# A change to a kernel

A Trainium2 kernel in raw Bass. Each change is traced through the code before it is run; then its result is given, and at the end why.

## The inputs

From the reference program:

~~~python
kernel_name = 'mk_seq_postln_d1_jaxref_r4_78abd4'
~~~

The reference program's inputs, by name, type and shape:

~~~text
L0_attn_x: float32 [8, 1024, 256]
L0_attn_c_attn_w: float32 [768, 256]
L0_attn_c_attn_b: float32 [768]
L0_attn_q2l_w: float32 [32, 16]
L0_attn_q2l_b: float32 [32]
L0_attn_kv2l_w: float32 [32, 16]
L0_attn_kv2l_b: float32 [32]
L0_attn_l2o_w: float32 [16, 32]
L0_attn_l2o_b: float32 [16]
L0_attn_wqk_w: float32 [32, 32]
L0_attn_wqk_b: float32 [32]
L0_attn_cproj_w: float32 [256, 256]
L0_attn_cproj_b: float32 [256]
L0_ffn_gate_w: float32 [256, 8]
L0_ffn_w1: float32 [8, 256, 512]
L0_ffn_b1: float32 [8, 512]
L0_ffn_ln1_g: float32 [8, 512]
L0_ffn_ln1_b: float32 [8, 512]
L0_ffn_w2: float32 [8, 512, 256]
L0_ffn_b2: float32 [8, 256]
L0_ffn_ln_g: float32 [256]
L0_ffn_ln_b: float32 [256]
~~~

## The kernel

This version passes the check below. Parts that the changes do not touch are left out, as marked.

~~~python
from contextlib import ExitStack
import numpy as np
import concourse.bass as bass
from concourse import mybir
F32, F32R, BF16 = mybir.dt.float32, mybir.dt.float32r, mybir.dt.bfloat16
I32, U32 = mybir.dt.int32, mybir.dt.uint32
ACT = mybir.ActivationFunctionType
ALU = mybir.AluOpType
AX_X = mybir.AxisListType.X
P = 128
B, T, C = 8, 1024, 256
NH, HD, L = 16, 16, 32
HG = P // L
GROUPS = NH // HG
KC = C // P
TB = T // P
HALF = 512
E, H = 8, 512
FC = H // P
TILES = B * TB
MAX_TILES = 2 * TILES + E
HALF_TILES = MAX_TILES // 2
CG = 4
BF16_BITS = ("mask", "before", "ones")
EPS = 1e-5
NEG = -1e30
STEPS = [(0, (0, 1)), (0, (2, 3)), (1, (0, 1)), (1, (2, 3)), (1, (4, 5)), (1, (6, 7))]
DIAG_STEPS = (0, 1, 4, 5)
UNITS = GROUPS * B
VW = HD + 1
def weight_phase(nc, dram, wts, consts, lat_dram):
    with ExitStack() as ctx:
        sb = lambda name, shape, dt=F32: ctx.enter_context(nc.sbuf_tensor(name, shape, dt))
        sem = lambda name: ctx.enter_context(nc.semaphore(name))
# ... lines 35 to 50 left out
        lat_ps = [ctx.enter_context(nc.psum_tensor(f"lat_ps{i}", [P, HALF], F32)) for i in range(4)]
        vo_ps = [ctx.enter_context(nc.psum_tensor(f"vo_ps{i}", [P, HALF], F32)) for i in range(2)]
        m_ps = ctx.enter_context(nc.psum_tensor("m_ps", [P, HALF], F32))
        b_ps = ctx.enter_context(nc.psum_tensor("b_ps", [P, HALF], F32))
# ... lines 55 to 57 left out
        block = ctx.enter_context(nc.Block())
# ... lines 59 to 64 left out
        def _(sp):
            for dst, name in loads:
                sp.dma_start(dst[:], dram[name]).then_inc(loaded, 16)
            sp.wait_ge(split, 1)
            for g in range(GROUPS):
                for i, src in enumerate((lat_hi, lat_lo)):
                    sp.dma_start(lat_dram[g, :, :, :, i, :],
                                 src[:, :, :, P * g:P * g + P].bitcast(F32)).then_inc(lat_kept, 16)
            sp.wait_ge(lat_kept, 16 * 2 * GROUPS)
        @block.tensor
        def _(pe):
            pe.wait_ge(loaded, 16 * len(loads))
            for i in range(2):
                last = nc.tensor.matmul(m_ps[:, 0:P], kv_bd[:, i, :], lo_bd[:, i, :], start=i == 0, stop=i == 1)
            last.then_inc(m_done, 1)
            for kc in range(KC):
                for side in range(2):
                    for i in range(2):
                        nc.tensor.matmul(lat_ps[2 * kc + side][:, 2 * P * i:2 * P * i + 2 * P],
                                         wn[:, 2 * side + i, P * kc:P * kc + P], bd_lat[:, side, :],
                                         start=True, stop=True)
            for side in range(2):
                for g in range(GROUPS):
                    nc.tensor.matmul(b_ps[:, GROUPS * side + g:GROUPS * side + g + 1],
                                     bd_lat[:, side, P * (g % 2):P * (g % 2) + P],
                                     b_cols[:, 2 * side + g // 2:2 * side + g // 2 + 1], start=True, stop=True)
            pe.wait_ge(m_copied, 1)
            for kc in range(KC):
                for i in range(2):
                    nc.tensor.matmul(vo_ps[kc][:, P * i:P * i + P], wn[:, 4 + i, P * kc:P * kc + P], vo_m[:],
                                     start=True, stop=True)
            for i in range(2):
                cols = slice(2 * P + P * i, 2 * P + P * i + P)
                nc.tensor.matmul(b_ps[:, cols], vo_m[:], bv_rep[:, i, :], start=True, stop=False)
                nc.tensor.matmul(b_ps[:, cols], lo_bd[:, 0, :], kvb_rep[:, 0, :], start=False, stop=False)
                last = nc.tensor.matmul(b_ps[:, cols], lo_bd[:, 1, :], kvb_rep[:, 1, :], start=False, stop=True)
            last.then_inc(folded, 1)
            pe.wait_ge(vo_b_ready, 1)
            for i in range(2):
                last = nc.tensor.matmul(m_ps[:, 0:C], vo_b[:, i, :], wts["cproj"][:, i, :], start=i == 0, stop=i == 1)
            last.then_inc(zb_done, 1)
        @block.vector
        def _(dve):
            dve.wait_ge(m_done, 1)
            nc.vector.tensor_copy(vo_m[:], m_ps[:, 0:P]).then_inc(m_copied, 1)
            nc.vector.tensor_scalar(wts["wqk"][:], wqk_raw[:], L ** -0.5, None, ALU.mult)
            nc.vector.tensor_scalar(wts["q_bias"][:], qb_raw[:], L ** -0.5, None, ALU.mult)
            dve.wait_ge(folded, 1)
            nc.vector.tensor_scalar(vo_b[:].rearrange("p i c -> p (i c)"), b_ps[:, 2 * P:4 * P], lo_b[:, 0:1], None,
                                    ALU.add).then_inc(vo_b_ready, 1)
            for kc in range(KC):
                for side in range(2):
                    nc.vector.tensor_copy(lat_hi[:, kc, side, :], lat_ps[2 * kc + side][:]).then_inc(hi_ready, 1)
                nc.vector.tensor_copy(wts["vo_hi"][:, kc, :], vo_ps[kc][:, 0:C]).then_inc(hi_ready, 1)
            dve.wait_ge(hi_ready, 3 * KC)
            for kc in range(KC):
                for side in range(2):
                    nc.vector.tensor_tensor(lat_lo[:, kc, side, :], lat_ps[2 * kc + side][:],
                                            lat_hi[:, kc, side, :].bitcast(F32), ALU.subtract)
                nc.vector.tensor_tensor(wts["vo_lo"][:, kc, :], vo_ps[kc][:, 0:C],
                                        wts["vo_hi"][:, kc, :].bitcast(F32), ALU.subtract)
            for side in range(2):
                nc.vector.tensor_scalar(wts["lat_bias"][:, side, :], b_ps[:, GROUPS * side:GROUPS * side + GROUPS],
                                        lat_b[:, side:side + 1], None, ALU.add)
            dve.wait_ge(zb_done, 1)
            nc.vector.tensor_tensor(wts["z_bias"][:], m_ps[:, 0:C], cproj_b[:], ALU.add).then_inc(split, 1)
            dve.wait_ge(split, 1)
PLACES = {
# ... lines 133 to 138 left out
def attention_phase(nc, dram, wts, consts, lat_dram, inv_dram, x1_dram, logits_dram):
    with ExitStack() as ctx:
        sb = lambda name, shape, dt=F32: ctx.enter_context(nc.sbuf_tensor(name, shape, dt))
        sem = lambda name: ctx.enter_context(nc.semaphore(name))
# ... lines 143 to 170 left out
        ring = [ctx.enter_context(nc.psum_tensor(f"ring{i}", [P, HALF], F32)) for i in range(4)]
        sc = [ctx.enter_context(nc.psum_tensor(f"scores_T{i}", [P, HALF], F32)) for i in range(3)]
        o_ps = ctx.enter_context(nc.psum_tensor("o_ps", [P, HALF], F32))
# ... lines 174 to 192 left out
        def step_blocks(s):
            c, pair = STEPS[s]
            blocks = [(kb, max(HALF * c, P * kb), HALF * (c + 1) - max(HALF * c, P * kb)) for kb in pair]
            return c, [(kb, q0, w, slice(HALF - w, HALF) if j == 0 else slice(HALF, HALF + w))
                       for j, (kb, q0, w) in enumerate(blocks)]
# ... lines 198 to 207 left out
            def put(name, *items):
                first, pace = PLACES[name]
                at.extend((first + pace * i, it) for i, it in enumerate(items))
# ... lines 211 to 244 left out
        RING = ("S", "U", "WQ", "MT", "C", "ZT", "G", "V")
# ... lines 246 to 261 left out
        block = ctx.enter_context(nc.Block())
# ... lines 263 to 328 left out
        def _(pe):
            for it in items:
# ... lines 331 to 407 left out
                elif kind == "MT":
                    pe.wait_ge(max_taken, 48 * n + 48)
                    nc.tensor.transpose(out[0:HG * TB, 0:P], neg_max[:, n % 2, :],
                                        consts["ident"][:]).then_inc(ring_full, 1)
                elif kind == "C":
                    tb = it[2]
                    if tb == 0:
                        pe.wait_ge(y_ready, 2 * n + 2)
                    for i in range(2):
                        last = nc.tensor.matmul(out[:, 0:C], y_T[:, i, P * tb:P * tb + P], wts["cproj"][:, i, :],
                                                start=i == 0, stop=i == 1)
                    last.then_inc(ring_full, 1)
                elif kind == "ZT":
                    tb = it[2]
                    pe.wait_ge(x1_ready, TB * n + tb + 1)
                    for kc in range(KC):
                        last = nc.tensor.transpose(out[:, P * kc:P * kc + P], z[:, tb, P * kc:P * kc + P],
                                                   consts["ident"][:])
                    last.then_inc(ring_full, 1)
                elif kind == "G":
                    tb = it[2]
                    pe.wait_ge(z_T_ready, TB * n + tb + 1)
                    for kc in range(KC):
                        last = nc.tensor.matmul(out[:, 0:E], z_T[:, tb % 2, P * kc:P * kc + P],
                                                wts["gate"][:, kc, :], start=kc == 0, stop=kc == KC - 1)
                    last.then_inc(ring_full, 1)
        @block.scalar
        def _(act):
            for it in items:
# ... lines 437 to 449 left out
                elif kind == "U":
                    side, part = it[2:]
                    act.wait_ge(ring_full, place + 1)
                    if part == 0 and n:
                        for signal in stacked[side]:
                            act.wait_ge(signal, 48 * n)
                    nc.scalar.activation(u[side][:, HALF * part:HALF * part + HALF], src[:], ACT.Identity,
                                         bias=wts["lat_bias"][:, side, n % GROUPS:n % GROUPS + 1]
# ... lines 458 to 463 left out
                elif kind == "KH":
                    cols = slice(HALF * it[2], HALF * it[2] + HALF)
                    act.wait_ge(rope_done[1], 2 * n + it[2] + 1)
                    nc.scalar.activation(hi[1][:, cols].bitcast(F32R), u[1][:, cols],
                                         ACT.Identity).then_inc(k_hi_ready, 1)
                elif kind == "MT":
                    act.wait_ge(ring_full, place + 1)
                    if n:
                        act.wait_ge(max_row, 64 * n)
                    nc.scalar.activation(max_hi[:], src[0:HG * TB, 0:P], ACT.Identity).then_inc(max_hi_ready, 1)
                elif kind == "OE":
                    c = it[2]
# ... lines 476 to 479 left out
                    if n == 0 and c == 0:
                        act.wait_ge(consts_set, 3)
                    nc.scalar.activation(o_sb[:, HALF * c:HALF * c + HALF], o_ps[:], ACT.Identity).then_inc(o_moved, 1)
                elif kind == "V":
                    i = it[2]
# ... lines 485 to 487 left out
                    nc.scalar.activation(v_ones[:, n % 2, 2 * i:2 * i + 2, :, 0:HD],
                                         src[:].rearrange("p (t h d) -> p t h d", t=2, h=NH),
                                         ACT.Identity).then_inc(v_ready, 1)
                elif kind == "ZT":
                    tb = it[2]
                    act.wait_ge(ring_full, place + 1)
                    if TB * n + tb >= 2:
                        act.wait_ge(logits_ready, TB * n + tb - 1)
                    nc.scalar.activation(z_T[:, tb % 2, :], src[:, 0:C], ACT.Identity).then_inc(z_T_ready, 1)
        @block.vector
        def _(dve):
            nc.vector.memset(v_ones[:], 1.0).then_inc(consts_set, 1)
            nc.vector.memset(o_ps[:], 0.0).then_inc(consts_set, 1)
            for it in items:
# ... lines 502 to 515 left out
                elif kind == "QL":
# ... lines 517 to 520 left out
                    nc.vector.scalar_tensor_tensor(out=u[0][:, cols].bitcast(F32R), in0=src[:],
                                                   scalar=wts["q_bias"][:, 0:1], in1=hi[0][:, cols],
                                                   op0=ALU.add, op1=ALU.subtract).then_inc(q_lo_ready, 1)
                elif kind == "KL":
                    part = it[2]
# ... lines 526 to 529 left out
                elif kind == "S":
# ... lines 531 to 534 left out
                    if qb >= 4 and part == 0:
                        nc.vector.tensor_reduce(neg_part[:, n % 2, col], src[:], AX_X, ALU.max,
                                                negate=True).then_inc(max_taken, 1)
                    else:
                        if part == 1:
# ... lines 540 to 553 left out
                elif kind == "C":
# ... lines 555 to 557 left out
                    if tb == 0:
                        dve.wait_ge(z_biased, n + 1)
                    nc.vector.tensor_tensor(z[:, tb, :], src[:, 0:C], z[:, tb, :], ALU.add).then_inc(z_ready, 1)
                    dve.wait_ge(z_ready, done)
                    nc.vector.bn_stats(z_stats[:, tb, :], z[:, tb, :]).then_inc(stats_ready, 1)
                    dve.wait_ge(stats_ready, done)
                    nc.vector.bn_aggr(z_mv[:, tb, :], z_stats[:, tb, :]).then_inc(mv_ready, 1)
                elif kind == "NX":
# ... lines 566 to 568 left out
                    nc.vector.tensor_scalar(z[:, tb, :], z[:, tb, :], z_mv[:, tb, 0:1], z_rstd[:, tb:tb + 1],
                                            ALU.subtract, ALU.mult).then_inc(x1_ready, 1)
                elif kind == "G":
                    tb = it[2]
                    dve.wait_ge(ring_full, place + 1)
                    if tb == 0 and n:
                        dve.wait_ge(logits_stored, 16 * n)
                    nc.vector.tensor_copy(logits[:, tb, :], src[:, 0:E]).then_inc(logits_ready, 1)
        @block.gpsimd
        def _(pool):
            nc.gpsimd.memset(half[:], -0.5).then_inc(half_set, 1)
            pool.wait_ge(half_set, 1)
            nc.gpsimd.memset(k_stack[3 * L:3 * L + 2, :, :, :].bitcast(F32), 1.0).then_inc(consts_set, 1)
            pool.wait_ge(consts_set, 3)
            zero = pool.to_reg(0.0)
            for it in items:
                kind, n = it[:2]
                if kind == "ROPE":
                    s, part, op = it[2:]
                    cols = slice(HALF * part, HALF * part + HALF)
                    done = 2 * n + part + 1
                    if op == 0:
                        pool.wait_ge(rot_loaded[s], 32 * n + 32)
                        nc.gpsimd.tensor_tensor(u[s][:, cols], u[s][:, cols], consts["cos"][:, cols],
                                                ALU.mult).then_inc(cos_done[s], 1)
                    elif op == 1:
                        nc.gpsimd.tensor_tensor(u_rot[s][:, cols], u_rot[s][:, cols], consts["sin"][:, cols],
                                                ALU.mult).then_inc(sin_done[s], 1)
                    else:
                        pool.wait_ge(cos_done[s], done)
                        pool.wait_ge(sin_done[s], done)
                        nc.gpsimd.tensor_tensor(u[s][:, cols], u[s][:, cols], u_rot[s][:, cols],
                                                ALU.add).then_inc(rope_done[s], 1)
                elif kind == "B":
                    s, h = it[2:]
                    if s in DIAG_STEPS:
                        w = step_blocks(s)[1][0][2]
                        pool.wait_ge(exp_done, 2 * (24 * n + HG * s + h + 1))
                        both = probs[:, s % 2, h, HALF - w:HALF + w].rearrange("p (j q) -> p j q", j=2)[:, :, 0:P]
                        nc.gpsimd.affine_select(both, both, [[0, 2], [1, P]], ALU.is_ge, zero, base=0,
                                                channel_multiplier=-1).then_inc(kept, 1)
                elif kind == "Y":
                    pool.wait_ge(inv_spread, 16 * n + 16)
                    pool.wait_ge(packed, 64 * n + 64)
                    pair = n % GROUPS // 2
                    nc.gpsimd.tensor_tensor(y_T[:, pair, :], y_T[:, pair, :], inv_rep[:], ALU.mult).then_inc(y_ready, 1)
                elif kind == "ZB":
                    pool.wait_ge(res_loaded, 16 * n + 16)
                    nc.gpsimd.tensor_tensor(z[:], z[:], wts["z_bias"][:].unsqueeze(1).to_broadcast([P, TB, C]),
                                            ALU.add).then_inc(z_biased, 1)
                elif kind == "NORM":
                    pool.wait_ge(mv_ready, TB * n + TB)
                    nc.gpsimd.tensor_scalar(z_ve[:], z_mv[:, :, 1], EPS, None, ALU.add).then_inc(ve_ready, 1)
                    pool.wait_ge(ve_ready, n + 1)
                    nc.gpsimd.tensor_tensor(z_rstd[:], z_ve[:], half[:], ALU.pow).then_inc(rstd_ready, 1)
def routing_phase(nc, dram, logits_dram, experts, routes, token_of_slot):
    with ExitStack() as ctx:
        sb = lambda name, shape, dt=F32: ctx.enter_context(nc.sbuf_tensor(name, shape, dt))
        sem = lambda name: ctx.enter_context(nc.semaphore(name))
# ... lines 628 to 634 left out
        before = sb("before", [P, P], BF16)
# ... lines 636 to 652 left out
        within_ps = ctx.enter_context(nc.psum_tensor("within_ps", [P, HALF], F32))
        count_ps = ctx.enter_context(nc.psum_tensor("count_ps", [P, HALF], F32))
        tok_ps = ctx.enter_context(nc.psum_tensor("tok_ps", [P, HALF], F32))
# ... lines 656 to 669 left out
        block = ctx.enter_context(nc.Block())
        @block.sync
        def _(sp):
            for dst, name in table_loads:
                sp.dma_start(dst[:], dram[name]).then_inc(tables, 16)
            sp.dma_start(logits[:], logits_dram.rearrange("b t p e -> p (b t) e")).then_inc(logits_loaded, 16)
            sp.dma_start(b_raw[:], dram["b12"]).then_inc(b_loaded, 16)
            for name in ("ln1_g", "ln1_b"):
                sp.dma_start(experts[name][:], dram[name]).then_inc(ln1_loaded, 16)
            sp.wait_ge(zero_set, 1)
            sp.dma_start(token_of_slot.rearrange("(p s) o -> p (s o)", p=P), zero_ids[:]).then_inc(zeroed, 16)
            for i, (w, e) in enumerate(parts):
                if i >= 2:
                    sp.wait_ge(w_lo_ready, i - 1)
                sp.dma_start(w_raw[i % 2][:], dram[w][:, e, :]).then_inc(w_loaded[i % 2], 16)
            sp.wait_ge(scattered, 16 * 2 * TILES)
            sp.dma_start(tok_rows[:], token_of_slot.rearrange("(a s p) o -> s a (p o)", a=2, p=P)).then_inc(
                tok_loaded, 16)
            sp.wait_ge(b_zeroed, 1)
            sp.wait_ge(b_split, 1)
            for i, part in enumerate((b_hi, b_lo)):
                sp.dma_start(experts["b"][i:i + 1].bitcast(F32), part[:].bitcast(F32)).then_inc(b_kept, 16)
            sp.wait_ge(b_kept, 32)
            sp.wait_ge(ln1_loaded, 32)
        @block.tensor
        def _(pe):
            pe.wait_ge(tables, 16 * len(table_loads))
            pe.wait_ge(pos_ready, 1)
            flat = chosen[:].rearrange("p t e -> p (t e)")
            nc.tensor.matmul(within_ps[:], before[:], flat, start=True, stop=True)
            nc.tensor.matmul(count_ps[:], ones[:], flat, start=True, stop=True).then_inc(counted, 1)
            pe.wait_ge(tok_f_ready, 1)
            for a in range(2):
                last = nc.tensor.transpose(tok_ps[:, HALF_TILES * a:HALF_TILES * (a + 1)], tok_f[:, a, :],
                                           routes["ident"][0:HALF_TILES, 0:HALF_TILES])
            last.then_inc(tok_turned, 1)
        @block.scalar
        def _(act):
            act.wait_ge(diff_ready, 1)
            nc.scalar.activation(tmp1[:], tmp1[:], ACT.Exp).then_inc(exp_ready, 1)
            for i, (w, e) in enumerate(parts):
                act.wait_ge(w_loaded[i % 2], 16 * (i // 2 + 1))
                nc.scalar.activation(of_expert(experts[w + "_hi"], e), w_raw[i % 2][:],
                                     ACT.Identity).then_inc(w_hi_ready, 1)
        @block.gpsimd
        def _(pool):
            nc.gpsimd.memset(zero_ids[:], 0).then_inc(zero_set, 1)
            pool.wait_ge(zeroed, 16)
            pool.wait_ge(tables, 16 * len(table_loads))
            pool.wait_ge(pos_ready, 2)
            for k in range(2):
                for j in range(TILES):
                    nc.gpsimd.indirect_dma_start(
                        token_of_slot, bass.IndirectOffsetOnAxis(routes["slot"][:, k, j:j + 1], 0),
                        ids[:, j:j + 1], None).then_inc(scattered, 16)
        @block.vector
        def _(dve):
            steps = [0]
            def then(ins):
                steps[0] += 1
                ins.then_inc(step, 1)
                dve.wait_ge(step, steps[0])
            def over_tiles(a):
                return a[:].unsqueeze(2).to_broadcast(full)
# ... lines 734 to 751 left out
            nc.vector.tensor_tensor(routes["weight"][:, 1, :], routes["weight"][:, 0, :], tmp1[:],
                                    ALU.mult).then_inc(pos_ready, 1)
            dve.wait_ge(counted, 1)
            counts = count_ps[:].rearrange("p (t e) -> p t e", e=E)
# ... lines 756 to 805 left out
def expert_phase(nc, experts, routes, x1_rows, y_rows):
    with ExitStack() as ctx:
        sb = lambda name, shape, dt=F32: ctx.enter_context(nc.sbuf_tensor(name, shape, dt))
        sem = lambda name: ctx.enter_context(nc.semaphore(name))
# ... lines 810 to 821 left out
        ps = lambda name: [ctx.enter_context(nc.psum_tensor(f"{name}{a}", [P, HALF], F32)) for a in range(2)]
# ... lines 823 to 826 left out
        stats_done, mv_done, ve_done, rstd_done = (sem("h_stats_done"), sem("h_mv_done"), sem("h_ve_done"),
                                                   sem("h_rstd_done"))
# ... lines 829 to 831 left out
        block = ctx.enter_context(nc.Block())
# ... lines 833 to 835 left out
        def _(pool):
            pool.wait_ge(half_set, 1)
            for k in range(-5, MAX_TILES):
                if tile(k + 5):
                    j = k + 5
                    if j >= 4:
                        pool.wait_ge(xt_full, j - 3)
                    nc.gpsimd.indirect_dma_start(
                        x_in[j % 4][:], None, x1_rows,
                        bass.IndirectOffsetOnAxis(routes["token"][:, j // HALF_TILES, j % HALF_TILES:j % HALF_TILES + 1], 0)
                    ).then_inc(x_in_loaded[j % 4], 16)
                if tile(k + 1):
                    j = k + 1
                    pool.wait_ge(ve_done, j + 1)
                    nc.gpsimd.tensor_tensor(h_rstd[j % 2][:], h_ve[j % 2][:], routes["minus_half"][:],
                                            ALU.pow).then_inc(rstd_done, 1)
        @block.sync
        def _(sp):
            for k in range(MAX_TILES):
                sp.wait_ge(y_ready, k + 1)
                sp.dma_start(y_rows[P * k:P * k + P, :], y_out[k % 2][:]).then_inc(y_stored[k % 2], 16)
            for a in range(2):
                sp.wait_ge(y_stored[a], 16 * HALF_TILES)
        @block.tensor
        def _(pe):
            def expert(j):
                return pe.value_load(routes["expert"][0:1, j:j + 1], min_val=0, max_val=E - 1)
            for k in range(-3, MAX_TILES + 1):
                if tile(k):
                    pe.wait_ge(h_norm_ready, k + 1)
                    if k >= 2:
                        pe.wait_ge(g_done, FC * (k - 1))
                    for f in range(FC):
                        last = nc.tensor.transpose(ht_ps[k % 2][:, P * f:P * f + P], h_norm[k % 2][:, P * f:P * f + P],
                                                   routes["ident"][:])
                    last.then_inc(ht_full, 1)
                if tile(k - 1):
                    j = k - 1
                    e = expert(j)
                    if j >= 2:
                        pe.wait_ge(y_ready, j - 1)
                    for i, part in enumerate(pairs):
                        pe.wait_ge(g_lo_ready, 2 * j + i + 1)
                        for f in range(part.start, part.stop):
                            for a, w in ((g_hi, "w2_hi"), (g_hi, "w2_lo"), (g_lo, "w2_hi")):
                                nc.tensor.matmul(y_ps[j % 2][:, 0:C], a[j % 2][:, f, :],
                                                 experts[w][:, bass.ds(e, 1), C * f:C * f + C], start=f == 0 and a is g_hi and w == "w2_hi",
                                                 stop=False)
                    nc.tensor.matmul(y_ps[j % 2][:, 0:C], routes["ones2"][:], experts["b"][:, bass.ds(e, 1), H:H + C],
                                     start=False, stop=True).then_inc(y_full, 1)
                if tile(k + 3):
                    j = k + 3
                    pe.wait_ge(x_in_loaded[j % 4], 16 * (j // 4 + 1))
                    if j >= 2:
                        pe.wait_ge(xe_lo_ready, j - 1)
                    for kc in range(KC):
                        last = nc.tensor.transpose(xt_ps[j % 2][:, P * kc:P * kc + P], x_in[j % 4][:, P * kc:P * kc + P],
                                                   routes["ident"][:])
                    last.then_inc(xt_full, 1)
                if tile(k + 2):
                    j = k + 2
                    e = expert(j)
                    pe.wait_ge(xe_lo_ready, j + 1)
                    if j >= 2:
                        pe.wait_ge(h_norm_ready, j - 1)
                    for kc in range(KC):
                        for a, w in ((x_hi, "w1_hi"), (x_hi, "w1_lo"), (x_lo, "w1_hi")):
                            nc.tensor.matmul(h_ps[j % 2][:], a[j % 2][:, kc, :], experts[w][:, bass.ds(e, 1), H * kc:H * kc + H],
                                             start=kc == 0 and a is x_hi and w == "w1_hi", stop=False)
                    nc.tensor.matmul(h_ps[j % 2][:], routes["ones2"][:], experts["b"][:, bass.ds(e, 1), 0:H],
                                     start=False, stop=True).then_inc(h_full, 1)
        @block.scalar
        def _(act):
            for k in range(-3, MAX_TILES + 1):
                if tile(k):
                    e = act.value_load(routes["expert"][0:1, k:k + 1], min_val=0, max_val=E - 1)
                    act.wait_ge(ht_full, k + 1)
                    if k >= 2:
                        act.wait_ge(g_lo_ready, 2 * (k - 1))
                        act.wait_ge(y_full, k - 1)
                    for i, part in enumerate(pairs):
                        for f in range(part.start, part.stop):
                            nc.scalar.activation(g[k % 2][:, f, :], ht_ps[k % 2][:, P * f:P * f + P], ACT.Gelu,
                                                 bias=experts["ln1_b"][:, f, bass.ds(e, 1)],
                                                 scale=experts["ln1_g"][:, f, bass.ds(e, 1)]).then_inc(g_done, 1)
                        act.wait_ge(g_done, FC * k + part.stop)
                        nc.scalar.activation(g_hi[k % 2][:, part, :], g[k % 2][:, part, :],
                                             ACT.Identity).then_inc(g_hi_ready, 1)
                if tile(k - 1):
                    j = k - 1
                    act.wait_ge(y_full, j + 1)
                    if j >= 2:
                        act.wait_ge(y_stored[j % 2], 16 * (j // 2))
                    nc.scalar.activation(y_out[j % 2][:], y_ps[j % 2][:, 0:C], ACT.Identity).then_inc(y_ready, 1)
                if tile(k + 3):
                    j = k + 3
                    act.wait_ge(xt_full, j + 1)
                    if j >= 2:
                        act.wait_ge(h_full, j - 1)
                    nc.scalar.activation(x_hi[j % 2][:].rearrange("p k t -> p (k t)"), xt_ps[j % 2][:, 0:C],
                                         ACT.Identity).then_inc(xe_hi_ready, 1)
        @block.vector
        def _(dve):
            nc.vector.memset(routes["minus_half"][:], -0.5).then_inc(half_set, 1)
            def split_g(k, i):
                part = pairs[i]
                dve.wait_ge(g_hi_ready, 2 * k + i + 1)
                nc.vector.tensor_tensor(g_lo[k % 2][:, part, :], g[k % 2][:, part, :],
                                        g_hi[k % 2][:, part, :].bitcast(F32), ALU.subtract).then_inc(g_lo_ready, 1)
            for k in range(-3, MAX_TILES + 1):
                if tile(k + 2):
                    j = k + 2
                    dve.wait_ge(xe_hi_ready, j + 1)
                    nc.vector.tensor_tensor(x_lo[j % 2][:].rearrange("p k t -> p (k t)"), xt_ps[j % 2][:, 0:C],
                                            x_hi[j % 2][:].rearrange("p k t -> p (k t)").bitcast(F32),
                                            ALU.subtract).then_inc(xe_lo_ready, 1)
                if tile(k + 1):
                    j = k + 1
                    dve.wait_ge(h_full, j + 1)
                    nc.vector.bn_stats(h_stats[j % 2][:], h_ps[j % 2][:]).then_inc(stats_done, 1)
                    dve.wait_ge(stats_done, j + 1)
                    nc.vector.bn_aggr(h_mv[j % 2][:], h_stats[j % 2][:]).then_inc(mv_done, 1)
                    dve.wait_ge(mv_done, j + 1)
                    nc.vector.tensor_scalar(h_ve[j % 2][:], h_mv[j % 2][:, 1:2], EPS, None, ALU.add).then_inc(ve_done, 1)
                if tile(k):
                    split_g(k, 0)
                if tile(k + 1):
                    j = k + 1
                    dve.wait_ge(rstd_done, j + 1)
                    if j >= 2:
                        dve.wait_ge(ht_full, j - 1)
                    nc.vector.tensor_scalar(h_norm[j % 2][:], h_ps[j % 2][:], h_mv[j % 2][:, 0:1], h_rstd[j % 2][:, 0:1],
                                            ALU.subtract, ALU.mult).then_inc(h_norm_ready, 1)
                if tile(k):
                    split_g(k, 1)
def combine_phase(nc, dram, routes, x1_dram, y_rows, out):
    with ExitStack() as ctx:
        sb = lambda name, shape, dt=F32: ctx.enter_context(nc.sbuf_tensor(name, shape, dt))
        sem = lambda name: ctx.enter_context(nc.semaphore(name))
        n_groups = TILES // CG
        y = [[sb(f"y{k}_{a}", [P, CG, C]) for a in range(3)] for k in range(2)]
        x1 = [sb(f"x1_{a}", [P, CG, C]) for a in range(3)]
        xb = [sb(f"xb_{a}", [P, CG, C]) for a in range(2)]
        f = [sb(f"f_{a}", [P, CG, C]) for a in range(2)]
        v = [sb(f"v_{a}", [P, CG, C]) for a in range(2)]
        o = [sb(f"o_{a}", [P, CG, C]) for a in range(2)]
        g_rep, b_rep = sb("ln_g_rep", [P, C]), sb("ln_b_rep", [P, C])
        stats = sb("c_stats", [P, 2, CG, 6])
        mv = sb("c_mv", [P, 2, 2, CG, 2])
        ve = sb("c_ve", [P, 2, CG])
        sd = sb("c_sd", [P, 2, CG])
        guess, err = sb("c_guess", [P, 2, CG]), sb("c_err", [P, 2, CG])
        rstd = sb("c_rstd", [P, 2, 2, CG])
        nmr = sb("c_nmr", [P, 2, CG])
        gb_loaded = sem("gb_loaded")
        x1_loaded = [sem(f"x1_loaded{a}") for a in range(3)]
        y_loaded = [sem(f"y_loaded{a}") for a in range(3)]
        xb_ready, mixed_one, mixed = sem("xb_ready"), sem("mixed_one"), sem("mixed")
        stats_done = [sem("c_stats_done0"), sem("c_stats_done1")]
        mv_done = [sem("c_mv_done0"), sem("c_mv_done1")]
        ve_done = [sem("c_ve_done0"), sem("c_ve_done1")]
        sd_done = [sem("c_sd_done0"), sem("c_sd_done1")]
        guessed = [sem("c_guessed0"), sem("c_guessed1")]
        rstd_done = [sem("c_rstd_done0"), sem("c_rstd_done1")]
        scaled, v_done, nmr_done, out_ready = sem("c_scaled"), sem("v_done"), sem("nmr_done"), sem("out_ready")
        stored = [sem("stored0"), sem("stored1")]
        tiles_of = lambda m: m.rearrange("(n t p) c -> n p t c", t=CG, p=P)
        block = ctx.enter_context(nc.Block())
        @block.sync
        def _(sp):
            sp.dma_start(g_rep[:], dram["ln_g"]).then_inc(gb_loaded, 16)
            sp.dma_start(b_rep[:], dram["ln_b"]).then_inc(gb_loaded, 16)
            for n in range(n_groups + 3):
                if n < n_groups:
                    if n >= 3:
                        sp.wait_ge(mixed_one, CG * (n - 2))
                        sp.wait_ge(xb_ready, n - 2)
                    sp.dma_start(x1[n % 3][:], tiles_of(x1_dram)[n]).then_inc(x1_loaded[n % 3], 16)
                if n >= 3:
                    m = n - 3
                    sp.wait_ge(out_ready, CG * (m + 1))
                    sp.dma_start(tiles_of(out)[m], o[m % 2][:]).then_inc(stored[m % 2], 16)
            for a in range(2):
                sp.wait_ge(stored[a], 16 * n_groups // 2)
        @block.gpsimd
        def _(pool):
            pool.wait_ge(gb_loaded, 32)
            def add_bias(n):
                pool.wait_ge(x1_loaded[n % 3], 16 * (n // 3 + 1))
                if n >= 2:
                    pool.wait_ge(v_done, CG * (n - 1))
                nc.gpsimd.tensor_tensor(xb[n % 2][:], x1[n % 3][:], b_rep[:].unsqueeze(1).to_broadcast([P, CG, C]),
                                        ALU.add).then_inc(xb_ready, 1)
            for n in range(n_groups + 1):
                if n < n_groups:
                    if n >= 3:
                        pool.wait_ge(mixed, CG * (n - 2))
                    for t in range(CG):
                        for k in range(2):
                            nc.gpsimd.indirect_dma_start(
                                y[k][n % 3][:, t, :], None, y_rows,
                                bass.IndirectOffsetOnAxis(routes["slot"][:, k, CG * n + t:CG * n + t + 1], 0)
                            ).then_inc(y_loaded[n % 3], 16)
                if n >= 1:
                    add_bias(n - 1)
        @block.vector
        def _(dve):
            def first(n):
                a, d = n % 3, n % 2
                dve.wait_ge(x1_loaded[a], 16 * (n // 3 + 1))
                dve.wait_ge(y_loaded[a], 16 * 2 * CG * (n // 3 + 1))
                for t in range(CG):
                    j = CG * n + t
                    nc.vector.scalar_tensor_tensor(out=f[d][:, t, :], in0=y[0][a][:, t, :],
                                                   scalar=routes["weight"][:, 0, j:j + 1], in1=x1[a][:, t, :],
                                                   op0=ALU.mult, op1=ALU.add).then_inc(mixed_one, 1)
                for t in range(CG):
                    j = CG * n + t
                    dve.wait_ge(mixed_one, CG * n + t + 1)
                    nc.vector.scalar_tensor_tensor(out=f[d][:, t, :], in0=y[1][a][:, t, :],
                                                   scalar=routes["weight"][:, 1, j:j + 1], in1=f[d][:, t, :],
                                                   op0=ALU.mult, op1=ALU.add).then_inc(mixed, 1)
                moments(0, n, f[d], mixed)
            def moments(i, n, src, signal):
                d = n % 2
                for t in range(CG):
                    dve.wait_ge(signal, CG * n + t + 1)
                    nc.vector.bn_stats(stats[:, i, t, :], src[:, t, :]).then_inc(stats_done[i], 1)
                for t in range(CG):
                    dve.wait_ge(stats_done[i], CG * n + t + 1)
                    nc.vector.bn_aggr(mv[:, i, d, t, :], stats[:, i, t, :]).then_inc(mv_done[i], 1)
                dve.wait_ge(mv_done[i], CG * n + CG)
                nc.vector.tensor_scalar(ve[:, i, :], mv[:, i, d, :, 1], EPS, None, ALU.add).then_inc(ve_done[i], 1)
            def invert(i, n):
                dve.wait_ge(sd_done[i], n + 1)
                nc.vector.reciprocal(guess[:, i, :], sd[:, i, :]).then_inc(guessed[i], 1)
                dve.wait_ge(guessed[i], 3 * n + 1)
                nc.vector.tensor_tensor(err[:, i, :], ve[:, i, :], guess[:, i, :], ALU.mult).then_inc(guessed[i], 1)
                dve.wait_ge(guessed[i], 3 * n + 2)
                nc.vector.scalar_tensor_tensor(out=err[:, i, :], in0=err[:, i, :], scalar=-0.5, in1=guess[:, i, :],
                                               op0=ALU.mult, op1=ALU.mult).then_inc(guessed[i], 1)
                dve.wait_ge(guessed[i], 3 * n + 3)
                nc.vector.scalar_tensor_tensor(out=rstd[:, i, n % 2, :], in0=err[:, i, :], scalar=1.5,
                                               in1=guess[:, i, :], op0=ALU.add, op1=ALU.mult).then_inc(rstd_done[i], 1)
            def second(n):
                d = n % 2
                for t in range(CG):
                    nc.vector.scalar_tensor_tensor(out=v[d][:, t, :], in0=f[d][:, t, :], scalar=mv[:, 0, d, t, 0:1],
                                                   in1=g_rep[:], op0=ALU.subtract, op1=ALU.mult).then_inc(scaled, 1)
                dve.wait_ge(rstd_done[0], n + 1)
                dve.wait_ge(xb_ready, n + 1)
                for t in range(CG):
                    dve.wait_ge(scaled, CG * n + t + 1)
                    nc.vector.scalar_tensor_tensor(out=v[d][:, t, :], in0=v[d][:, t, :],
                                                   scalar=rstd[:, 0, d, t:t + 1], in1=xb[d][:, t, :],
                                                   op0=ALU.mult, op1=ALU.add).then_inc(v_done, 1)
                moments(1, n, v[d], v_done)
            def third(n):
                d = n % 2
                invert(1, n)
                dve.wait_ge(rstd_done[1], n + 1)
                nc.vector.scalar_tensor_tensor(out=nmr[:, d, :], in0=mv[:, 1, d, :, 0], scalar=-1.0,
                                               in1=rstd[:, 1, d, :], op0=ALU.mult, op1=ALU.mult).then_inc(nmr_done, 1)
            dve.wait_ge(gb_loaded, 32)
            for n in range(n_groups + 1):
                if n < n_groups:
                    if n >= 2:
                        dve.wait_ge(v_done, CG * (n - 1))
                        dve.wait_ge(sd_done[0], n)
                    first(n)
                if n >= 1:
                    third(n - 1)
                if n < n_groups:
                    invert(0, n)
                    if n >= 2:
                        dve.wait_ge(out_ready, CG * (n - 1))
                    second(n)
        @block.scalar
        def _(act):
            def root(i, n):
                act.wait_ge(ve_done[i], n + 1)
                nc.scalar.activation(sd[:, i, :], ve[:, i, :], ACT.Sqrt).then_inc(sd_done[i], 1)
            for n in range(n_groups + 1):
                if n < n_groups:
                    if n >= 1:
                        act.wait_ge(rstd_done[0], n)
                    root(0, n)
                if n >= 1:
                    m, d = n - 1, (n - 1) % 2
                    act.wait_ge(nmr_done, m + 1)
                    if m >= 2:
                        act.wait_ge(stored[d], 16 * (m // 2))
                    for t in range(CG):
                        nc.scalar.activation(o[d][:, t, :], v[d][:, t, :], ACT.Identity,
                                             bias=nmr[:, d, t:t + 1], scale=rstd[:, 1, d, t:t + 1]).then_inc(out_ready, 1)
                if n < n_groups:
                    root(1, n)
def attention_weights(ctx, nc, routes):
    sb = lambda name, shape, dt=F32: ctx.enter_context(nc.sbuf_tensor(name, shape, dt))
    wts = {"lat_bias": sb("lat_bias", [P, 2, GROUPS]), "vo_hi": sb("vo_hi", [P, KC, C], F32R),
           "vo_lo": sb("vo_lo", [P, KC, C], F32R), "wqk": sb("wqk", [P, P]), "q_bias": sb("q_bias", [P, 1]),
           "cproj": sb("cproj_w", [P, KC, C]), "z_bias": sb("z_bias", [P, C]), "gate": sb("gate_w", [P, KC, E])}
    consts = {"cos": sb("cos", [P, T]), "sin": sb("sin", [P, T]), "ident": routes["ident"],
              "mask": sb("mask", [P, HALF], BF16)}
    return wts, consts
def build(nc, dram, out):
    dram = {k: ap.bitcast(BF16) if k in BF16_BITS else ap for k, ap in dram.items()}
    x1 = nc.dram_tensor("x1", (B, T, C), F32).ap()
    logits = nc.dram_tensor("gate_logits", (B, TB, P, E), F32).ap()
    token_of_slot = nc.dram_tensor("token_of_slot", (MAX_TILES * P, 1), I32).ap()
    y_rows = nc.dram_tensor("y_rows", (MAX_TILES * P, C), F32).ap()
    lat = nc.dram_tensor("lat_split", (GROUPS, P, KC, 2, 2, P), F32).ap()
    inv = nc.dram_tensor("inv_sums", (UNITS, HG, T), F32).ap()
    with ExitStack() as ctx:
        sb = lambda name, shape, dt=F32: ctx.enter_context(nc.sbuf_tensor(name, shape, dt))
        routes = {"ident": sb("ident", [P, P])}
# ... lines 1152 to 1155 left out
        routes.update({"weight": sb("weight", [P, 2, TILES]), "slot": sb("slot", [P, 2, TILES], I32)})
        with ExitStack() as ffn:
            sb = lambda name, shape, dt=F32: ffn.enter_context(nc.sbuf_tensor(name, shape, dt))
# ... lines 1159 to 1184 left out
def latent_rows():
    p = np.arange(P)
    return 2 * (p % (P // 2) // HG) + p // (P // 2), p % HG
def rope_tables():
    inv = (np.float32(1.0) / np.float32(10000.0) ** (np.arange(0, L, 2, dtype=np.float32) / np.float32(L)))
    freq = np.outer(np.arange(T, dtype=np.float32), inv.astype(np.float32)).astype(np.float32)
    cos = np.repeat(np.cos(freq), 2, axis=1).T
    sin = np.repeat(np.sin(freq), 2, axis=1).T * np.tile(np.array([-1, 1], np.float32), L // 2)[:, None]
    latent, _ = latent_rows()
    return cos[latent].astype(np.float32), sin[latent].astype(np.float32)
def block_diag(a, n):
    out = np.zeros((n * a.shape[0], n * a.shape[1]), a.dtype)
    for i in range(n):
        out[i * a.shape[0]:(i + 1) * a.shape[0], i * a.shape[1]:(i + 1) * a.shape[1]] = a
    return out
def bf16_bits(a):
    return (np.ascontiguousarray(a, dtype=np.float32).view(np.uint32) >> 16).astype(np.uint16)
def layouts(i):
# ... lines 1203 to 1213 left out
    d = {
# ... lines 1215 to 1221 left out
        "kvb_rep": rows(np.repeat(np.tile(a["L0_attn_kv2l_b"], 8)[:, None], P, 1)),
        "lo_b": np.tile(a["L0_attn_l2o_b"], 8)[:, None],
# ... lines 1224 to 1230 left out
def kernel(**inputs):
    import concourse.bacc as bacc
    from concourse.bass_utils import run_bass_kernel_spmd
    nc = bacc.Bacc("TRN2", target_bir_lowering=False, num_devices=1)
    arrays = layouts(inputs)
    dram = {k: nc.dram_tensor("in_" + k, v.shape, mybir.dt.from_np(v.dtype), kind="ExternalInput").ap()
            for k, v in arrays.items()}
    out = nc.dram_tensor("out", (B, T, C), F32, kind="ExternalOutput").ap()
    build(nc, dram, out)
    r = run_bass_kernel_spmd(nc, [{"in_" + k: v for k, v in arrays.items()}], core_ids=[0])
    return r.results[0]["out"]
~~~

## The check

Each version is built for the chip and then run in the instruction-level simulator with its race detector on. The run must end, and the outputs must be finite and agree with the reference within bounds. A version can fail by a data race, a semaphore race, a deadlock, NaN or inf, wrong values, a read of memory that it has not written, or a refusal by the build. The simulator fills memory that was never written with NaN and refuses most reads of bytes that still belong to an earlier tile.

## Change 1, to the kernel above

~~~diff
--- before.py
+++ after.py
@@ -976,7 +976,7 @@
         y = [[sb(f"y{k}_{a}", [P, CG, C]) for a in range(3)] for k in range(2)]
         x1 = [sb(f"x1_{a}", [P, CG, C]) for a in range(3)]
         xb = [sb(f"xb_{a}", [P, CG, C]) for a in range(2)]
-        f = [sb(f"f_{a}", [P, CG, C]) for a in range(2)]
+        diag = [sb(f"diag_{a}", [P, CG, 2, P]) for a in range(2)]
         v = [sb(f"v_{a}", [P, CG, C]) for a in range(2)]
         o = [sb(f"o_{a}", [P, CG, C]) for a in range(2)]
         g_rep, b_rep = sb("ln_g_rep", [P, C]), sb("ln_b_rep", [P, C])
@@ -987,10 +987,13 @@
         guess, err = sb("c_guess", [P, 2, CG]), sb("c_err", [P, 2, CG])
         rstd = sb("c_rstd", [P, 2, 2, CG])
         nmr = sb("c_nmr", [P, 2, CG])
-        gb_loaded = sem("gb_loaded")
+        f_ps = [[ctx.enter_context(nc.psum_tensor(f"f_ps{a}_{i}", [P, HALF], F32)) for i in range(CG // 2)]
+                for a in range(3)]
+        f = lambda n, t: f_ps[n % 3][t // 2][:, C * (t % 2):C * (t % 2) + C]
+        gb_loaded, diag_ready = sem("gb_loaded"), sem("diag_ready")
         x1_loaded = [sem(f"x1_loaded{a}") for a in range(3)]
         y_loaded = [sem(f"y_loaded{a}") for a in range(3)]
-        xb_ready, mixed_one, mixed = sem("xb_ready"), sem("mixed_one"), sem("mixed")
+        xb_ready, mixed = sem("xb_ready"), sem("mixed")
         stats_done = [sem("c_stats_done0"), sem("c_stats_done1")]
         mv_done = [sem("c_mv_done0"), sem("c_mv_done1")]
         ve_done = [sem("c_ve_done0"), sem("c_ve_done1")]
@@ -1008,7 +1011,7 @@
             for n in range(n_groups + 3):
                 if n < n_groups:
                     if n >= 3:
-                        sp.wait_ge(mixed_one, CG * (n - 2))
+                        sp.wait_ge(mixed, CG * (n - 2))
                         sp.wait_ge(xb_ready, n - 2)
                     sp.dma_start(x1[n % 3][:], tiles_of(x1_dram)[n]).then_inc(x1_loaded[n % 3], 16)
                 if n >= 3:
@@ -1038,29 +1041,29 @@
                             ).then_inc(y_loaded[n % 3], 16)
                 if n >= 1:
                     add_bias(n - 1)
+        @block.tensor
+        def _(pe):
+            for n in range(n_groups):
+                pe.wait_ge(x1_loaded[n % 3], 16 * (n // 3 + 1))
+                pe.wait_ge(diag_ready, 2 * CG * (n + 1))
+                pe.wait_ge(y_loaded[n % 3], 16 * 2 * CG * (n // 3 + 1))
+                if n >= 3:
+                    pe.wait_ge(scaled, CG * (n - 2))
+                for t in range(CG):
+                    nc.tensor.matmul(f(n, t), routes["ident"][:], x1[n % 3][:, t, :], start=True, stop=False)
+                    for k in range(2):
+                        last = nc.tensor.matmul(f(n, t), diag[n % 2][:, t, k, :], y[k][n % 3][:, t, :],
+                                                start=False, stop=k == 1)
+                    last.then_inc(mixed, 1)
         @block.vector
         def _(dve):
             def first(n):
-                a, d = n % 3, n % 2
-                dve.wait_ge(x1_loaded[a], 16 * (n // 3 + 1))
-                dve.wait_ge(y_loaded[a], 16 * 2 * CG * (n // 3 + 1))
-                for t in range(CG):
-                    j = CG * n + t
-                    nc.vector.scalar_tensor_tensor(out=f[d][:, t, :], in0=y[0][a][:, t, :],
-                                                   scalar=routes["weight"][:, 0, j:j + 1], in1=x1[a][:, t, :],
-                                                   op0=ALU.mult, op1=ALU.add).then_inc(mixed_one, 1)
-                for t in range(CG):
-                    j = CG * n + t
-                    dve.wait_ge(mixed_one, CG * n + t + 1)
-                    nc.vector.scalar_tensor_tensor(out=f[d][:, t, :], in0=y[1][a][:, t, :],
-                                                   scalar=routes["weight"][:, 1, j:j + 1], in1=f[d][:, t, :],
-                                                   op0=ALU.mult, op1=ALU.add).then_inc(mixed, 1)
-                moments(0, n, f[d], mixed)
+                moments(0, n, lambda t: f(n, t), mixed)
             def moments(i, n, src, signal):
                 d = n % 2
                 for t in range(CG):
-                    dve.wait_ge(signal, CG * n + t + 1)
-                    nc.vector.bn_stats(stats[:, i, t, :], src[:, t, :]).then_inc(stats_done[i], 1)
+                    dve.wait_ge(signal, CG * n + (t + 1, t // 2 * 2 + 2)[i == 0])
+                    nc.vector.bn_stats(stats[:, i, t, :], src(t)).then_inc(stats_done[i], 1)
                 for t in range(CG):
                     dve.wait_ge(stats_done[i], CG * n + t + 1)
                     nc.vector.bn_aggr(mv[:, i, d, t, :], stats[:, i, t, :]).then_inc(mv_done[i], 1)
@@ -1080,7 +1083,7 @@
             def second(n):
                 d = n % 2
                 for t in range(CG):
-                    nc.vector.scalar_tensor_tensor(out=v[d][:, t, :], in0=f[d][:, t, :], scalar=mv[:, 0, d, t, 0:1],
+                    nc.vector.scalar_tensor_tensor(out=v[d][:, t, :], in0=f(n, t), scalar=mv[:, 0, d, t, 0:1],
                                                    in1=g_rep[:], op0=ALU.subtract, op1=ALU.mult).then_inc(scaled, 1)
                 dve.wait_ge(rstd_done[0], n + 1)
                 dve.wait_ge(xb_ready, n + 1)
@@ -1089,7 +1092,7 @@
                     nc.vector.scalar_tensor_tensor(out=v[d][:, t, :], in0=v[d][:, t, :],
                                                    scalar=rstd[:, 0, d, t:t + 1], in1=xb[d][:, t, :],
                                                    op0=ALU.mult, op1=ALU.add).then_inc(v_done, 1)
-                moments(1, n, v[d], v_done)
+                moments(1, n, lambda t: v[d][:, t, :], v_done)
             def third(n):
                 d = n % 2
                 invert(1, n)
@@ -1115,7 +1118,18 @@
             def root(i, n):
                 act.wait_ge(ve_done[i], n + 1)
                 nc.scalar.activation(sd[:, i, :], ve[:, i, :], ACT.Sqrt).then_inc(sd_done[i], 1)
+            def diagonals(n):
+                if n >= 2:
+                    act.wait_ge(mixed, CG * (n - 1))
+                for t in range(CG):
+                    for k in range(2):
+                        j = CG * n + t
+                        nc.scalar.activation(diag[n % 2][:, t, k, :], routes["ident"][:], ACT.Identity,
+                                             scale=routes["weight"][:, k, j:j + 1]).then_inc(diag_ready, 1)
+            diagonals(0)
             for n in range(n_groups + 1):
+                if n + 1 < n_groups:
+                    diagonals(n + 1)
                 if n < n_groups:
                     if n >= 1:
                         act.wait_ge(rstd_done[0], n)
~~~

### Trace

1. The hunks, in order.
- SBUF `f` (2 × [P, 4, 256]) is replaced by `diag` (2 × [P, 4, 2, 128]), 4096 bytes per partition each, the same size.
- New PSUM `f_ps`, 3 × 2 tensors of [P, 512] fp32; `f(n, t)` is columns 256·(t%2) onward of `f_ps[n%3][t//2]`. New semaphore `diag_ready`; `mixed_one` is dropped.
- SP: the reload of `x1[n%3]` waits on `mixed` in place of `mixed_one`.
- New PE block: three matmuls per tile into `f(n, t)`, incrementing `mixed`. DVE `first` loses two waits and eight ops; `moments` takes a function and a new wait count.
- `second` reads `f(n, t)` from PSUM.
- `moments(1, ...)` gets a lambda over `v[d]`.
- ACT: new `diagonals(n)` writes `diag[n%2]`, increments `diag_ready`.

2. Space and legality. Six tensors of 2 KiB per partition take six of eight banks; `combine_phase` has no other PSUM tensor, and the printed phases free theirs through their own `ExitStack`. The part of `build` that calls the phases is left out. Each matmul has fp32 SBUF operands, lhsT [128, 128], rhs [128, 256], output inside one bank. `bn_stats` reads 256 columns from PSUM. The `scalar_tensor_tensor` in `second` has one PSUM tensor input, `g_rep` and the scalar in SBUF; the Trainium skill, "PSUM — Partial Sum Buffer", allows VectorE one tensor input from PSUM. The activation's `scale` is a [128, 1] fp32 pointer. `routes["ident"]` and `routes["weight"]` are allocated in the outer `ctx`; the printed lines write only `weight[:, 1, :]`, and the load of `ident` is left out, though `expert_phase` reads it earlier.

3. Values. `diag[:, t, k, :]` = ident × weight[p], a diagonal matrix, equal to its transpose. The group gives x1 + w0·y0 + w1·y1, with j = 4n + t as before: the sum that the removed ops formed. Can tile 1's `start=True` spoil tile 0 in the same bank? The same PSUM page states that the first flag clears the written-bits of the whole bank but not the data, and that matmuls start and complete in program order. Tile 0's three matmuls precede tile 1's start, no later matmul adds to tile 0, and the data stays. On reuse (n = 3, bank `f_ps[0][0]`) each tile again opens with `start=True` and overwrites.

4. `diag_ready` and `diag`. ACT issues `diagonals(0)`, then `diagonals(n+1)` for n = 0..14: 16 calls of 8 increments, one producer, total 128. PE waits for 8, 16, ..., 128 at n = 0, 1, ..., 15. Does ACT overwrite `diag[n%2]` under the PE? `diagonals(2)` waits `mixed >= 4`, the end of group 0, the last reader of `diag[0]`; `diagonals(15)` waits 56, the end of group 13, which used `diag[1]`. The increments sit on the last matmul of each tile, which completes after the two before it.

5. PE write against DVE read within a group. For i = 0 the index `[i == 0]` picks `t // 2 * 2 + 2`: waits of 4n+2, 4n+2, 4n+4, 4n+4. At n = 0, `bn_stats` on tile 0 waits for `mixed >= 2`, so both halves of `f_ps[0][0]` are finished while the PE works in `f_ps[0][1]`. At n = 15 the last wait is 64, the final count of `mixed`. For i = 1 the index picks t+1 on `v_done`, unchanged. No bank is shared in time. ACT touches no PSUM in this phase.

6. Bank reuse. PE group n ≥ 3 waits `scaled >= 4(n-2)`: n = 3 needs 4, n = 9 needs 28, n = 15 needs 52, the four reads of `second(n-3)`. Are the `bn_stats` reads of group n−3 covered too? In `moments(0, n-3)` the DVE waits `stats_done[0] >= 4(n-3)+4` before the last `bn_aggr`, earlier in its stream than `second(n-3)`, so they are complete before those `scaled` increments. The reads in `second(n)` follow the DVE's own wait `mixed >= 4n+4`.

7. Removed waits in `first`: `x1_loaded`, `y_loaded`, and `mixed_one`. The DVE no longer reads `x1` or `y`; the PE carries the first two with the same counts. Can loads of group n+3 fill the count for group n? `y_loaded[n%3]` target 128 at n = 0; Pool issues group 3's gathers only after `mixed >= 4`, which follows the PE's wait. For `x1_loaded`, SP waits `mixed >= 4(n-2)` and `xb_ready >= n-2`, which cover both waiters, PE and `add_bias`, and both readers of `x1[n%3]`. The Pool wait on `mixed` now covers the PE's reads of `y`.

8. New DVE neighbours. `first(n)` now opens with `bn_stats` into `stats[:, 0, t]`, after `second(n-1)`, which ends by writing `ve[:, 1]`. The last reader of `stats[:, 0]` is `bn_aggr` of group n−1, closed by `dve.wait_ge(mv_done[0], CG*n)`. The overwrite of `ve[:, 0]`: ACT's read is closed by `sd_done[0]` in `invert(0, n-1)`, the DVE's read by the `guessed` waits. The overwrite of `mv[:, 0, d]` follows `v_done >= 4(n-1)`, which follows the `scaled` waits.

9. New ACT neighbours. `diagonals(n+1)` lies between `root(1, n-1)` (writes `sd[:, 1]`) and `root(0, n)` (writes `sd[:, 0]`); neither touches `diag`, `ident` or `weight`. Do the old ACT orderings lean on the removed ops? `root(1, n)` overwrites `sd[:, 1]` after `ve_done[1] >= n+1`, which the DVE raises in `second(n)`, after `third(n-1)` has finished its reciprocal. `nmr[:, d]` is rewritten in `third(n-1)`, DVE trip n; its reader for group n−3 is closed by `out_ready >= 4(n-2)` in trip n−1. None of these passes through `mixed_one`.

10. Deadlock. PE group 0 needs SP's load, Pool's gathers and `diagonals(0)`, none of which waits on the PE. ACT trip 0 runs `diagonals(1)` with no wait, then `root(0, 0)`. ACT trip 1: `diagonals(2)` needs group 0 only. ACT trip 5: `diagonals(6)` needs PE group 4, which needs `diagonals(4)` (trip 3), `second(1)` (needs `root(0, 1)`, trip 1, and `add_bias(1)`, Pool trip 2), and Pool's gathers of group 4 (`mixed >= 8`, after `add_bias(2)`, which waits `v_done >= 4`). SP's load of `x1` group 4 follows the store of group 0, needing `out_ready >= 4` from ACT trip 1. DVE `first(n)` precedes `third(n-1)` and needs PE group n: could that group need ACT's output for group n−1? It needs `diagonals(n)`, in ACT trip n−1, and the store of group n−4, both earlier. Every wait points to an earlier trip; the last, ACT trip 14, needs `mixed >= 56`.

11. Weighing. No certain or possible race, cycle or overflow appears in the printed lines. The riskiest new access is the `bn_stats` read of a bank that two tiles share, closed by the wait `t // 2 * 2 + 2` on `mixed`; next is the bank's reuse, closed by `pe.wait_ge(scaled, CG * (n - 2))`. The remaining doubt is the rounding of fp32 matmuls against the bound, on which the Trainium skill does not say enough to expect a miss. The version should pass.

Verdict before the run: it passes the check (chance of passing: 88 in 100).

### Result

The version passed the check.

## Why change 1 passed

A near version failed with a data race:

~~~text
PsumBankConflict: PSUM bank conflict (core 0): DVE READ(f_ps0_0) and the earlier PE WRITE(f_ps0_0) both use PSUM bank 0, partitions 0-31, and nothing orders them: the earlier instruction is PE instruction #9816 and engine DVE is only synchronized with PE instructions through #9813.
Prior Instruction I-50774 :  PE Matmult out=[dt.float32@f_ps0_0_set+256:[[512, 128], [1, 256]]] in=[dt.float32@y1_0_set+256:[[1024, 128], [1, 256]], dt.float32@diag_0_set+384:[[1024, 128], [1, 128]]] start_tensor_calc=False stop_tensor_calc=True tile_size=(128, 128) tile_position=(0, 0)  update:S[mixed]++1
[cut]
~~~

From that version to this one:

~~~diff
--- before.py
+++ after.py
@@ -1063,5 +1063,5 @@
                 d = n % 2
                 for t in range(CG):
-                    dve.wait_ge(signal, CG * n + t + 1)
+                    dve.wait_ge(signal, CG * n + (t + 1, t // 2 * 2 + 2)[i == 0])
                     nc.vector.bn_stats(stats[:, i, t, :], src(t)).then_inc(stats_done[i], 1)
                 for t in range(CG):
~~~

The change holds because no two engines are in one PSUM bank at once. `f(n, t)` puts tiles 0 and 1 into the two 256-column halves of `f_ps[n % 3][0]`. The deciding rule is in the Trainium skill, "PSUM — Partial Sum Buffer": two engines collide on one bank and quadrant even at disjoint columns. The message agrees, naming bank 0, partitions 0-31.

The line that keeps it right is `dve.wait_ge(signal, CG * n + (t + 1, t // 2 * 2 + 2)[i == 0])`. On `mixed` it waits 4n+2, 4n+2, 4n+4, 4n+4, so both tiles of a bank are finished before `bn_stats` reads either.

The near version waited `CG * n + t + 1`, which is 1 for tile 0 of group 0. The message's matmul writes `f_ps0_0_set+256` from `y1_0_set+256` and `diag_0_set+384`: t = 1, k = 1; in group 0 that is the increment to 2. DVE was synchronized through #9813, three instructions before #9816, matching tile 1's three matmuls. The reader is not named; it is likely `bn_stats` of tile 0 in group 0.

That wait stood in the original kernel, where `f` lay in SBUF and DVE alone wrote it. Bank reuse is closed by `pe.wait_ge(scaled, CG * (n - 2))`; no version without it is shown. The pass settles nothing about the chip.

The trace in hindsight. Step 1 miscounts: `first` loses three `dve.wait_ge` lines, on `x1_loaded`, `y_loaded` and `mixed_one`, not two waits; step 7 lists all three, so nothing rests on the slip. In step 10, "Every wait points to an earlier trip" is too wide: `root(0, n)` waits for `ve_done[0]` from the same trip's `first(n)`, which forms no cycle because `first(n)` does not wait on it. Step 5 decided it: it counted the waits 4n+2, 4n+2, 4n+4, 4n+4 and saw that `mixed >= 2` finishes both halves of `f_ps[0][0]`, the order that the near version lacked. Step 6 closed the reuse of banks. Step 2 rested on left-out lines for the phase calls in `build`, the load of `ident` and the write of `weight[:, 0, :]`, and said so. The result settles step 11's doubt on fp32 matmul rounding for the simulator and these inputs, and confirms that the build accepts the six banks and the new operands.

To carry over. When a change moves a buffer from SBUF into PSUM and packs two tiles into one 2 KiB bank, check that the reader's wait counts the last matmul into that bank, not only into its own columns, and that the bank's next matmul waits for the last read.
